# A change to a kernel

A Trainium2 kernel in raw Bass. Each change is traced through the code before it is run; then its result is given, and at the end why.

## The inputs

The reference program's inputs, by name, type and shape:

~~~text
x: float32 [12500, 64]
src: int32 [212500]
dst: int32 [212500]
edge_attr_16: float32 [212500, 16]
L0_gnn_enc_W: float32 [64, 64]
L0_gnn_enc_b: float32 [64]
L0_gnn_msg_W1: float32 [3, 144, 64]
L0_gnn_msg_b1: float32 [3, 64]
L0_gnn_msg_W2: float32 [3, 64, 64]
L0_gnn_msg_b2: float32 [3, 64]
L0_gnn_gru_Wih: float32 [3, 64, 192]
L0_gnn_gru_Whh: float32 [3, 64, 192]
L0_gnn_gru_bih: float32 [3, 192]
L0_gnn_gru_bhh: float32 [3, 192]
L0_gnn_ro_W1: float32 [64, 64]
L0_gnn_ro_b1: float32 [64]
L0_gnn_ro_W2: float32 [64, 64]
L0_gnn_ro_b2: float32 [64]
~~~

## The kernel

This version passes the check below. Parts that the changes do not touch are left out, as marked.

~~~python
import concourse.bass as bass
from concourse import mybir
from contextlib import ExitStack
F32 = mybir.dt.float32
BF16 = mybir.dt.bfloat16
I32 = mybir.dt.int32
U32 = mybir.dt.uint32
U8 = mybir.dt.uint8
ALU = mybir.AluOpType
ACT = mybir.ActivationFunctionType
AX = mybir.AxisListType
LAYERS = 3
HID = 64
EDGE_DIM = 16
NODES = 12500
EDGES = 212500
EDGE_TILES = 8
STEP = EDGE_TILES * 128
STEPS = -(-EDGES // STEP)
WINDOW = 96
KEDGE = WINDOW + 1 + EDGE_DIM
GROUP = 4
GROUPS = STEPS // GROUP
BLOCKS = 2
RUN = EDGE_TILES // BLOCKS
PAIR = 2 * HID
HOT = WINDOW + 2
LOADS = 16 * (1 + GROUP)
REACH = 48
AHEAD = 22
ROWS = BLOCKS * REACH
LOOP_STEPS = 8
LOOPS = STEPS // LOOP_STEPS
CHUNK = 468
CPART = CHUNK // 4
CHUNKS = -(-NODES // CHUNK)
LOOPED = CHUNKS - 1
HALF = LOOP_STEPS // 2
NPAD = CHUNKS * CHUNK
NWIN = NPAD + WINDOW
MAX_PASSES = NODES // WINDOW + 1
LAST_NODES = NODES - (CHUNKS - 1) * CHUNK
LAST_PARTS = -(-LAST_NODES // 8) * 2
NLAST = (CHUNKS - 1) * CHUNK + LAST_PARTS * 4
END_PARTS = 96
END = NLAST - 2 * END_PARTS
SPANS = [(c * CHUNK, CHUNK // 4, 4) for c in range(CHUNKS - 1)] + [((CHUNKS - 1) * CHUNK, (END - (CHUNKS - 1) * CHUNK) // 4, 4), (END, END_PARTS, 2)]
FAST_CHUNKS = len(SPANS)
END_STAGES = [[(FAST_CHUNKS - 1, j) for j in range(LOOP_STEPS)],
              [(FAST_CHUNKS - 1, 0), (FAST_CHUNKS - 2, 5), (FAST_CHUNKS - 1, 1), (FAST_CHUNKS - 1, 2), (FAST_CHUNKS - 2, 6),
               (FAST_CHUNKS - 1, 3), (FAST_CHUNKS - 1, 4), (FAST_CHUNKS - 2, 7), (FAST_CHUNKS - 1, 5), (FAST_CHUNKS - 1, 6), (FAST_CHUNKS - 1, 7)]]
GATHER_SLOTS = LOOP_STEPS
EARLY = 2
LATE = (CHUNKS - 1) * CHUNK
LATE_BLOCKS = 3
LATE_ROWS = (NLAST - LATE) // LATE_BLOCKS
QUARTER = STEP // 4
LATE_HOTS = 4 * LATE_BLOCKS
LAST_EDGES = EDGES - (STEPS - 1) * STEP
LAST_TILES = -(-LAST_EDGES // 128)
LAST_ROWS = LAST_EDGES - (LAST_TILES - 1) * 128
assert STEPS == GROUP * GROUPS and LAST_TILES == RUN + 1
SHORT = 16 * (EDGE_TILES - LAST_TILES)
CREDIT = GATHER_SLOTS
ROW_SLOTS = 7
ROW_BYTES = 4 * HID
SINGLE_TILE = EDGE_TILES - 1
SP_ROWS = 64
PIECES = 4
AHEAD_OF = 5
PIECE = (128 - SP_ROWS) // PIECES
SINGLE_SEMS = 4
SINGLES = GROUPS - 1
PAIRS = CHUNKS // 2
X_PIECES = [(0, 1), (1, 4), (4, 9), (9, 14)]
ENC_PAIRS = PAIRS + 1
UNITS = 2 * ENC_PAIRS
STAGES = 4
# ... lines 79 to 85 stand in the diff
PACKS = -(-EDGES // PACK)
PACK_PAD = -(-PACKS // GROUP) * GROUP
PACK_SINGLES = 48
MORE_EVERY = 16
MORE_AT = 9
MORE = PACK_SINGLES * GROUP // MORE_EVERY
PACK_ROW_STEPS = PACK_SINGLES + MORE
PACK_AHEAD = 26
PACK_RATE = NODES * PACK / EDGES
PACK_SLACK = 40.0
OUTSIDE = 5000
SHIFTS = 5
QUARTERS = 4
WIDE = QUARTER + (1 << SHIFTS)
LOWS = (0, 9, 25, 41)
OPENS = tuple(QUARTER * q + low for q, low in enumerate(LOWS))
PASS_WIDE = tuple(QUARTER + sum(1 << j for j in range(k + 1, SHIFTS)) for k in range(SHIFTS))
MOVES_AT = tuple(sum(-(-wide // 4) * 4 for wide in PASS_WIDE[:k]) for k in range(SHIFTS + 1))
EVEN_PASSES = 3
FILLED = PACK - OPENS[-1]
MOST = tuple((OPENS[q] + WIDE - 1, LOWS[q] + WIDE - QUARTER - 1) for q in range(QUARTERS - 1)) + ((PACK, LOWS[-1] + WIDE - QUARTER - 1),)
LEAST = ((OPENS[1], LOWS[1]), (OPENS[2], PACK_AHEAD), (OPENS[3], LOWS[3]), (PACK, PACK - STEP))
WHOLE_LEAST = len(MOST) + len(LEAST) - 1
BATCH = 128 // QUARTERS
BATCHES = -(-PACKS // BATCH)
PACK_ROWS = BATCHES * BATCH
BATCH_GROUPS = 6
FIRST_JOB = 1
PREP_SLOTS = 6
PREP_OPS = 24
PAIR_JOBS = EDGE_DIM // 2
JOBS = 1 + PAIR_JOBS
BATCH_OPS = PREP_OPS + 2 + JOBS * SHIFTS
BATCH_TURNS = 1 + JOBS
INT_WIDE = 2 * WIDE + 2
ATTR_SLOTS = 4
PACKED_ALL = 16 * BATCHES * QUARTERS * (2 + PAIR_JOBS)
assert PREP_SLOTS + 2 * JOBS == GROUP * BATCH_GROUPS and FIRST_JOB + BATCHES * BATCH_GROUPS <= GROUPS - 4
assert OPENS[2] == 537 and MOST[1][1] < REACH and MOST[-1][1] - PACK_AHEAD < REACH and PASS_WIDE[0] + 1 <= WIDE
assert MOVES_AT[EVEN_PASSES] <= 1024 and MOVES_AT[SHIFTS] - MOVES_AT[EVEN_PASSES] <= 1024
PIECE_PACKS = 25
PIECES_ALL = -(-PACKS // PIECE_PACKS)
PAIRED = PACKS // 2
STEPS_OF = (STEPS, PACKS, PACKS)
GROUPS_OF = (GROUPS, PACK_PAD // GROUP, PACK_PAD // GROUP)
FIRST_STEP = (0, STEPS, STEPS + PACKS)
FIRST_GROUP = (0, GROUPS, GROUPS + PACK_PAD // GROUP)
ALL_GROUPS = sum(GROUPS_OF)
SINGLES_OF = (SINGLES, PACK_SINGLES, PACK_SINGLES)
FIRST_SINGLE = (0, SINGLES, SINGLES + PACK_ROW_STEPS)
PACK_START = [-int(-(end + PACK_SLACK) // PACK_RATE) for end in [CHUNK * (c + 1) for c in range(LOOPS)] + [END]]
assert PACK_START[LOOPS - 2] + LOOP_STEPS <= PACK_START[LOOPS - 1] == PACKS - 4 and PACK_START[LOOPS] == PACKS - 2
assert all(b - a in (7, 8) for a, b in zip(PACK_START[:LOOPS - 1], PACK_START[1:LOOPS - 1]))
GRU_OPS = 6
NORM_OPS = 9
EPS = 1e-5
def build(nc, io):
    with ExitStack() as ctx:
        def sb(name, shape, dt=F32):
            return ctx.enter_context(nc.sbuf_tensor(name, shape, dt))
        def sem(name):
            return ctx.enter_context(nc.semaphore(name))
        p_tab = [nc.dram_tensor(f"p_tab{l}", [NPAD, HID], F32).ap() for l in range(LAYERS)]
# ... lines 149 to 173 left out
        w1_edges = sb("w1_edges", [128, LAYERS, EDGE_TILES * HID])
# ... lines 175 to 218 left out
        x_halves = sums[:, 0:ENC_PAIRS * CHUNK]
        idx_all = sb("idx_all", [128, STEPS, EDGE_TILES], U32)
# ... lines 221 to 223 left out
        dst_steps = sums[0:STEPS // 2, ENC_PAIRS * CHUNK:ENC_PAIRS * CHUNK + 2 * STEP].bitcast(I32).rearrange("p (j e) -> p j e", j=2)
# ... lines 225 to 240 left out
        raw_nodes = zr[0:GROUPS, 0:128].bitcast(I32)
# ... lines 242 to 302 left out
        free = ENC_PAIRS * CHUNK + 2 * STEP
# ... lines 304 to 320 left out
        moves_ps = [bank[0][:, BLOCKS * PAIR:], bank[4][:, BLOCKS * PAIR:]]
        move_of = [moves_ps[k >= EVEN_PASSES].bitcast(U8)[:, at:at + PASS_WIDE[k]]
                   for k, at in enumerate([MOVES_AT[k] - MOVES_AT[EVEN_PASSES] * (k >= EVEN_PASSES) for k in range(SHIFTS)])]
        node_ps = [bank[0][:, 0:BLOCKS * PAIR], bank[4][:, 0:BLOCKS * PAIR]]
        fold_ps = sum_ps[:, 0:WINDOW]
        spots_ps = sum_ps[:, 256:256 + HOT]
        row_ps = sum_ps[:, 256 + HOT:257 + HOT]
        count_ps = sum_ps[0:34, 128:128 + WINDOW]
        pack_row_ps = sum_ps[:, 257 + HOT:258 + HOT]
        loop_ps = count_ps[0:EDGE_DIM]
        consts = sem("consts")
        dst_in = sem("dst_in")
        steps_in = sem("steps_in")
        weights_in = sem("weights_in")
        extremes = sem("extremes")
        reduced = sem("reduced")
        ranges_ps = sem("ranges_ps")
        setup = sem("setup")
        vw_ps = sem("vw_ps")
        vw_sb = sem("vw_sb")
        zero_rows = sem("zero_rows")
        zeroed = sem("zeroed")
        cleared = sem("cleared")
        sums_clear = sem("sums_clear")
        state_in = sem("state_in")
        nodes_in = [sem(f"nodes_in{s}") for s in range(2)]
        bias_ready = sem("bias_ready")
        enc_bias_ps = sem("enc_bias_ps")
        enc_bias = sem("enc_bias")
        idx_all_in = sem("idx_all_in")
        first_in = sem("first_in")
        first_done = sem("first_done")
        rel_stored = sem("rel_stored")
        apart_done = sem("apart_done")
        prepared = sem("prepared")
        edges_in = [sem(f"edges_in{s}") for s in range(2)]
        rows_in = [sem(f"rows_in{s}") for s in range(2)]
        ahead_in = [sem(f"ahead_in{s}") for s in range(2)]
        windows_clear = sem("windows_clear")
        shifted = sem("shifted")
        ranged = sem("ranged")
        bias_rows = sem("bias_rows")
        hot_t_made = sem("hot_t_made")
        mixed = sem("mixed")
        with_edge = sem("with_edge")
        joined = sem("joined")
        masked = sem("masked")
        folded = sem("folded")
        spread_out = sem("spread_out")
        kept = sem("kept")
        counted = sem("counted")
        in_psum = sem("in_psum")
        enc_in = sem("enc_in")
        x_in = [sem(f"x_in{q}") for q in range(len(X_PIECES))]
        w1_ps = sem("w1_ps")
        w1_sb = sem("w1_sb")
        enc_projected = sem("enc_projected")
        enc_staged = sem("enc_staged")
        stored = [sem(f"stored{s}") for s in range(STAGES)]
        idx_first_in = sem("idx_first_in")
        ahead = [sem(f"ahead{s}") for s in range(PRE)]
        idx_in = [sem(f"idx_in{h}") for h in range(2)]
# ... lines 383 to 388 stand in the diff
        act_singles = [sem(f"act_singles{s}") for s in range(SINGLE_SEMS)]
        early_in = sem("early_in")
        slots_clear = sem("slots_clear")
        late_in = sem("late_in")
        late_ready = sem("late_ready")
        late_mixed = sem("late_mixed")
        late_added = sem("late_added")
        hot_t_ready = sem("hot_t_ready")
        hot_ready = sem("hot_ready")
        flipped = sem("flipped")
        pick_ready = sem("pick_ready")
        combined = sem("combined")
        added = sem("added")
        msg_ready = sem("msg_ready")
        scattered = sem("scattered")
        summed = sem("summed")
        windows = sem("windows")
        window_step = sem("window_step")
        pass_read = sem("pass_read")
        chunk_h_in = sem("chunk_h_in")
        chunk_in = sem("chunk_in")
        enc_ps = sem("enc_ps")
        enc_h = sem("enc_h")
        gates_ps = sem("gates_ps")
        zr_ready = sem("zr_ready")
        gru = sem("gru")
        n_ready = sem("n_ready")
        h_kept = sem("h_kept")
        projected = sem("projected")
        staged = sem("staged")
        hid_ps = sem("hid_ps")
        hid_ready = sem("hid_ready")
        y_ps = sem("y_ps")
        xr_in = sem("xr_in")
        norm = sem("norm")
        sd_ready = sem("sd_ready")
        out_done = sem("out_done")
        pairs_in = sem("pairs_in")
        measures = sem("measures")
        next_in = sem("next_in")
        next_made = sem("next_made")
        starts_in = sem("starts_in")
        loops_in = sem("loops_in")
        loop_ready = sem("loop_ready")
        attrs_in = [sem(f"attrs_in{s}") for s in range(2)]
        looped = sem("looped")
        loop_steps = sem("loop_steps")
        ints_in = sem("ints_in")
        plane_in = [sem(f"plane_in{s}") for s in range(ATTR_SLOTS)]
        press = sem("press")
        packed = sem("packed")
        packed_whole = sem("packed_whole")
        turns = sem("turns")
        pack_idx_in = sem("pack_idx_in")
        piece_in = [sem(f"piece_in{s}") for s in range(2)]
        remasked = sem("remasked")
        pack_nodes_in = sem("pack_nodes_in")
        pack_offsets_made = sem("pack_offsets_made")
        loop_pre = sem("loop_pre")
        loop_act = sem("loop_act")
        loop_added = sem("loop_added")
        def done(k):
            return k + (CREDIT + 1)
# ... lines 452 to 468 left out
        def enc_rows(table, i):
            rows = table.rearrange("(c p j) f -> p c (j f)", p=CPART, j=4)
            return rows[:, i::ENC_PAIRS]
# ... lines 472 to 556 left out
        def single_rows(eng, kind, l, m, first, n, landed):
# ... lines 558 to 562 left out
            for at in range(first, first + n, PIECE):
                row = offsets_row(l, m)
                here = row_starts[row:row + 1, at:at + PIECE]
                starts = nc.values_load_multi_w_load_instructions(
                    here, engines=(kind,), min_val=0, max_val=(NODES - 1) * ROW_BYTES,
                    skip_runtime_bounds_check_because="src holds nodes, and a row of the table is as long as the factor")[1]
# ... lines 569 to 579 left out
            if l:
                return packed_stages(m)
            i, j = m // LOOP_STEPS, m % LOOP_STEPS
            if i == 0:
                return []
            if i < LOOPS - 1:
                return [(i - 1, j)]
            if j < HALF:
                return [(i - 1, 2 * j), (i - 1, 2 * j + 1)]
            return ([(i, 0), (i, 1), (i, 2)], [(i, 3), (i, 4), (i, 5)], [(i, 6), (i, 7), (i + 1, 0), (i + 1, 1), (i + 1, 2)],
                    [(i + 1, 3), (i + 1, 4)])[j - HALF]
        def packed_stages(m):
            if m >= PACKS - 4:
                return ([(LOOPS - 1, 0), (LOOPS - 1, 1), (LOOPS - 1, 2)], [(LOOPS - 1, 3), (LOOPS - 1, 4), (LOOPS - 1, 5), (LOOPS, -1)],
                        [(LOOPS - 1, 6), (LOOPS - 1, 7), (LOOPS, 0), (LOOPS, 1), (LOOPS, 2)],
                        [(LOOPS, 3), (LOOPS, 4), (LOOPS + 1, -1)])[m - PACKS + 4]
            due = [(c, m - PACK_START[c]) for c in range(LOOPS)]
            return [(c, j) for c, j in due if -1 <= j < LOOP_STEPS]
        def last_of(l, c):
            if l:
                return FIRST_STEP[l] + (PACK_START[c] if c <= LOOPS else PACKS) - 1
            return (8 * c + 7 if c < LOOPS - 1 else STEPS - HALF - 1 if c == LOOPS - 1 else
                                STEPS - HALF if c == LOOPS else STEPS - 1)
        def nth(l, c):
            return c + l * FAST_CHUNKS
        def wide(c):
            return SPANS[c][1] * SPANS[c][2]
        def span_rows(table, c):
            at, p, each = SPANS[c]
            return table[at:at + p * each].rearrange("(p j) f -> p j f", j=each)
        def nodes_of(c):
            return slice(SPANS[c][0], SPANS[c][0] + wide(c))
        def loops_of(c):
            return (zr_ps if c < FAST_CHUNKS - 1 else bank[4][:, BLOCKS * PAIR:])[0:HID]
        def results_of(c):
            return (bank[0] if c == LOOPS else n_ps)[0:SPANS[c][1], 0:SPANS[c][2] * HID]
        def group_bases(eng, kind, l, g):
            starts = pack_starts if l else base_i[:]
            return nc.values_load_multi_w_load_instructions(
                starts[0:1, GROUP * g:GROUP * (g + 1)], engines=(kind,), min_val=0, max_val=NODES,
                skip_runtime_bounds_check_because="a first destination of a step, at most NODES")[1]
        def parts(c):
            return LAST_PARTS if isinstance(c, int) and c == CHUNKS - 1 else CPART
        def chunk_rows(table, c, n=CPART):
            rows = table.rearrange("(c p j) f -> c p j f", p=CPART, j=4)
            return rows[bass.ds(c, 1), 0:n].rearrange("o p j f -> (o p) j f")
        enc_ps_of = [sum_ps, zr_ps, n_ps, pq_ps]
        fused_ps = [work_ps[:, 512 * l:512 * (l + 1)] for l in range(LAYERS)]
        def pq_view(ps, n=CPART):
            return ps[0:n, :].rearrange("p (j t f) -> p j t f", j=4, t=2)
        block = ctx.enter_context(nc.Block())
        @block.sync
        def _(sp):
            sp.dma_start(enc_wt[HID:128], io["enc_wt"]).then_inc(enc_in, 16)
            sp.dma_start(w1_nodes[HID:128], io["w1_nodes"]).then_inc(enc_in, 16)
            for q in range(len(X_PIECES)):
                piece = slice(X_PIECES[q][0] * CHUNK, X_PIECES[q][1] * CHUNK)
                sp.dma_start(x_halves[:, piece], io["x_halves"][:, piece]).then_inc(x_in[q], 16)
            sp.dma_start(idx_all[:, 0:PRE, :], io["src"][:, 0:PRE, :]).then_inc(idx_first_in, 16)
            for u in range(UNITS):
                i, s = u % ENC_PAIRS, u % STAGES
                halves = 2 if i + ENC_PAIRS < CHUNKS else 1
                table = p_tab[0] if u < ENC_PAIRS else q_tab[0][0:NPAD, :]
# ... lines 643 to 662 stand in the diff
                             first_rel.rearrange("r (s b p) -> r s b p", s=2, b=BLOCKS)[:, :, b]).then_inc(rel_stored, 16)
            sp.wait_ge(zeroed, 1)
            sp.dma_start(q_tab[0][NPAD:NWIN, :], zeros[0:WINDOW, 0:HID]).then_inc(zero_rows, 16)
            for l in range(1, LAYERS):
                sp.dma_start(q_tab[l][NLAST:NWIN, :].rearrange("(p j) f -> p j f", j=2),
                             zeros[0:(NWIN - NLAST) // 2, 0:2 * HID].rearrange("p (j f) -> p j f", j=2)).then_inc(zero_rows, 16)
            passes, slow = load_flags(sp)
            def lead(l, m, k, g, s):
                if s % HALF == 0:
                    h = s // HALF
                    sp.wait_ge(added, done(k) - (HALF + 1))
                    settle(sp)
                    sp.dma_start(idx[h][:], io["src"][:, bass.ds(m, HALF), :]).then_inc(idx_in[h], 16)
            def front(l, m, k, g, s):
                s = s % 2
                if isinstance(m, int) and m == 0:
                    all_stored(sp, l)
                sp.wait_ge(combined, slot_free(k))
                settle(sp)
                sp.dma_start(pick[s][WINDOW + 1:KEDGE, :].rearrange("f (t p) -> f t p", p=128),
                             io["edge_s"][bass.ds(m, 1)].rearrange("o (t f) p -> f (o t) p", f=EDGE_DIM)).then_inc(edge_in[s], 16)
                base = sp.value_load(base_i[0:1, bass.ds(m, 1)], min_val=0, max_val=NODES)
                sp.dma_start(source[0:WINDOW, l, s, :], q_tab[l][bass.ds(base, WINDOW), :]).then_inc(edge_in[s], 16)
            def end_pass(l, w, k):
                sp.sem_inc(pass_read, 1)
                sp.wait_ge(windows, (passes + 1) * l + w + 2)
                settle(sp)
            def end_passes(l):
                sp.wait_ge(windows, (passes + 1) * (l + 1) + 1)
                settle(sp)
            def chunk_begin(l, c):
                pass
            def chunk_stage(l, j, c, last):
                if l == LAYERS - 1 and j == 2:
                    sp.wait_ge(norm, c * NORM_OPS + 1)
                    settle(sp)
                    sp.dma_start(x_rows[0:parts(c)], chunk_rows(io["x_pad"], c, parts(c))).then_inc(xr_in, 16)
            sp.wait_ge(cleared, ONES)
            sp.wait_ge(zero_rows, 16 * LAYERS)
            sp.wait_ge(rel_stored, 16 * BLOCKS)
            def group_inputs(l, n, g):
                if n >= 2:
                    sp.wait_ge(mixed, begun(n - 1))
                count = min(GROUP, STEPS_OF[l] - GROUP * g)
                here = (pack_edges[GROUP * g:GROUP * g + count].rearrange("s q p -> q s p") if l else
                        io["edge_k"][g].rearrange("q (s p) -> q s p", p=128))
                sp.dma_start(attrs[n % 2][:, 0:count], here).then_inc(edges_in[n % 2], 16)
                first, wide = GROUP * 128 * g, count * 128
                rels = pack_rel_tab if l else rel_tab
                for b in range(BLOCKS):
                    sp.dma_start(hot_rows[n % 2][REACH * b:REACH * (b + 1), 0:wide],
                                 rels[b:b + 1, first:first + wide].to_broadcast([REACH, wide])).then_inc(rows_in[n % 2], 16)
                if l == 0:
                    if n == 1:
                        sp.wait_ge(next_made, 1)
                    if n >= 2:
                        sp.wait_ge(looped, n - 1)
                    sp.dma_start(edge_major[n % 2].rearrange("p b f g -> p (b f g)"), io["edge_m"][g]).then_inc(attrs_in[n % 2], 16)
            def ints_load(batch):
                if batch:
                    sp.wait_ge(turns, turned_by(batch - 1, 0))
                    sp.wait_ge(packed_whole, 16 * 2 * QUARTERS * batch)
                sp.dma_start(ints, io["dst_packs"][batch]).then_inc(ints_in, 16)
# ... lines 726 to 730 left out
            def piece_load(q, part):
# ... lines 732 to 739 left out
                if part < BLOCKS:
                    sp.dma_start(idx_all[:, first:end, half].bitcast(I32),
# ... lines 742 to 801 left out
                        if g - 1 < SINGLES_OF[l]:
                            single_rows(sp, mybir.EngineType.SP, l, GROUP * (g - 1) + GROUP - 1, 0, SP_ROWS, sp_singles)
                        if l == 0:
                            batch, at = job(g - 1)
                            if batch and at == 0:
                                ints_load(batch)
                            if batch is not None and at >= 2:
                                plane_load(batch, 2 * at - 3)
                                plane_load(batch, 2 * at - 2)
                        for q in range(PIECES_ALL):
                            at_l, at_g = piece_loaded_at(q)
                            if l == at_l and 0 <= g - at_g < 2 * BLOCKS:
                                piece_load(q, g - at_g)
                        if l == 0 and g == GROUPS - 4:
                            sp.wait_ge(press, BATCH_OPS * BATCHES)
                            sp.wait_ge(packed, PACKED_ALL)
                            sp.dma_start(pack_nodes[0:PACK_SINGLES], pack_src_t[GROUP - 1:GROUP * PACK_SINGLES:GROUP, STEP - 128:STEP]).then_inc(pack_nodes_in, 16)
                            sp.dma_start(pack_nodes[PACK_SINGLES:PACK_ROW_STEPS], pack_src_t[MORE_AT:MORE_EVERY * MORE:MORE_EVERY, STEP - 128:STEP]).then_inc(pack_nodes_in, 16)
                            for m in range(EARLY):
                                sp.dma_start(src_seen[m], pack_src_t[m:m + 1, :].to_broadcast([LATE_ROWS, STEP])).then_inc(early_in, 16)
                        group_inputs(l, n0 + g, g)
                        group_windows(l, n0 + g, g)
                        if more_singles(l, GROUP * g + 1):
                            single_rows(sp, mybir.EngineType.SP, l, GROUP * g + 1, 0, SP_ROWS // 2, sp_singles)
                        if l == LAYERS - 1:
                            for c in rows_due(g):
                                fast_rows(c)
                        if l == 0 and g % 2:
                            shift_counts(g // 2 - 1)
                            chunk_nodes(g // 2 + 1)
                    if l == 0:
                        shift_counts(LOOPED - 1)
                        shift_counts(LOOPED)
                for c in range(1, FAST_CHUNKS):
                    if all(c not in rows_due(g) for g in range(2, GROUPS_OF[LAYERS - 1])):
                        fast_rows(c)
            with sp.Else():
                for l in range(LAYERS):
                    run_slow(sp, l, passes, lead, front, None, None, chunk_begin, chunk_stage, end_pass, end_passes)
        @block.gpsimd
        def _(pool):
            nc.gpsimd.memset(ident[:], 1.0).then_inc(consts, 1)
            nc.gpsimd.iota(iota_i[:], pattern=[[1, HOT]], base=-1, channel_multiplier=0)
            nc.gpsimd.iota(row_i[:], pattern=[[0, 1]], base=0, channel_multiplier=1)
            final = (LOOPS - 1) * LOOP_STEPS
            nc.gpsimd.iota(stair_i[:, 0:final], pattern=[[CHUNK, LOOPS - 1], [0, LOOP_STEPS]], base=0, channel_multiplier=0)
            for first, end, node in ((final, final + HALF, (LOOPS - 1) * CHUNK), (final + HALF, final + HALF + 1, LOOPS * CHUNK),
                                     (final + HALF + 1, STEPS, END)):
                nc.gpsimd.iota(stair_i[:, first:end], pattern=[[0, end - first]], base=node, channel_multiplier=0)
            nc.gpsimd.iota(rungs_i[:], pattern=[[WINDOW, MAX_PASSES]], base=0, channel_multiplier=0)
            pool.wait_ge(consts, 1)
            nc.gpsimd.affine_select(out=ident[:], in_=ident[:], compare_op=ALU.is_equal, fill=0.0, base=0,
                                    pattern=[[-1, 128]], channel_multiplier=1).then_inc(consts, 1)
            pool.dma_start(enc_w[HID:128, :], io["enc_W"]).then_inc(weights_in, 16)
            pool.dma_start(enc_b[HID:128, :], io["enc_b"]).then_inc(weights_in, 16)
            pool.dma_start(w2t_b2[:], io["w2t_b2"]).then_inc(weights_in, 16)
            pool.dma_start(wih[:], io["wih"]).then_inc(weights_in, 16)
            pool.dma_start(bias_zr[:], io["bih"][0:128, :]).then_inc(weights_in, 16)
            pool.dma_start(bias_hzr[:], io["bhh"][0:128, :]).then_inc(weights_in, 16)
            pool.dma_start(bias_in[:], io["bih"][128:192, :]).then_inc(weights_in, 16)
            pool.dma_start(bias_hn[HID:128, :], io["bhh"][128:192, :]).then_inc(weights_in, 16)
            pool.dma_start(ro_w1[HID:128, :], io["ro_W1"]).then_inc(weights_in, 16)
            pool.dma_start(ro_b1[:], io["ro_b1"]).then_inc(weights_in, 16)
# ... lines 865 to 871 stand in the diff
            pool.wait_ge(consts, 2)
            ones = (pick[0][WINDOW:128, :], msg[0][:], pick[1][WINDOW:128, :], msg[1][:], hid[HID:HID + 1, :])
            for n, rows in enumerate(ones):
                if n:
                    pool.wait_ge(cleared, n)
                nc.gpsimd.memset(rows, 1.0).then_inc(cleared, 1)
            nc.gpsimd.memset(state[0:HID, :], 0.0).then_inc(cleared, 1)
            pool.wait_ge(idx_first_in, 16)
            for s in range(STAGES):
                pool.wait_ge(stored[s], 16 * len(range(s, ENC_PAIRS, STAGES)))
            for m in range(PRE):
                for t in range(gathers_of(0, m)):
                    pool.indirect_dma_start(
                        out=p_src[m][:, t, :], out_offset=None, in_=p_tab[0][0:NODES, :],
                        in_offset=bass.IndirectOffsetOnAxis(ap=idx_all[:, m, t:t + 1], axis=0)).then_inc(ahead[m], 16)
            passes, slow = load_flags(pool)
            def lead(l, m, k, g, s):
                h = s // HALF
                if s % HALF == 0:
                    pool.wait_ge(idx_in[h], arrivals(k, s, 16, LOOP_STEPS))
                pool.wait_ge(added, slot_free(k, GATHER_SLOTS))
                settle(pool)
                short = isinstance(m, int) and m == STEPS - 1
                for t in range(LAST_TILES if short else EDGE_TILES):
                    rows = LAST_ROWS if short and t == LAST_TILES - 1 else 128
                    pool.indirect_dma_start(
                        out=p_src[s][0:rows, t, :], out_offset=None, in_=p_tab[l][0:NODES, :],
                        in_offset=bass.IndirectOffsetOnAxis(ap=idx[h][0:rows, s % HALF, t:t + 1], axis=0)).then_inc(gathered[s], 16)
            def end_pass(l, w, k):
                pool.wait_ge(added, done(k))
                settle(pool)
                each = 16 * EDGE_TILES * STEPS // GATHER_SLOTS
                pool.inc_swdge_sem(gathered, [each] * (GATHER_SLOTS - 1) + [each - SHORT], mode="sub")
                pool.sem_inc(pass_read, 1)
            with pool.If(slow == 0):
                pool.wait_ge(idx_all_in, 16)
                for l in range(LAYERS):
                    if l:
                        pool.wait_ge(stored[0], 32 * (FAST_CHUNKS * (l - 1) + CHUNKS - 1) + ENC_STORED)
                        pool.wait_ge(slots_clear, EARLY * l)
                    if l == 1:
                        pool.wait_ge(pack_idx_in, 16 * BLOCKS * (PIECES_ALL - 1))
                    for m in range(0 if l else PRE, STEPS_OF[l]):
                        k, r = FIRST_STEP[l] + m, (FIRST_STEP[l] + m) % ROW_SLOTS
                        if l == 1 and m == PIECE_PACKS * (PIECES_ALL - 1):
                            pool.wait_ge(pack_idx_in, 16 * BLOCKS * PIECES_ALL)
                        if k >= ROW_SLOTS:
                            pool.wait_ge(joined, k - ROW_SLOTS + 1)
                        if early(l, m):
                            for t in range(gathers_of(l, m)):
                                pool.indirect_dma_start(
                                    out=p_src[r][:, t, :], out_offset=None, in_=p_tab[l][0:LATE, :],
                                    in_offset=bass.IndirectOffsetOnAxis(ap=idx_all[:, m, t:t + 1], axis=0),
                                    bounds_check=LATE - 1, oob_is_err=False).then_inc(gathered[r], 16)
                            continue
                        if m == (EARLY if l else PRE):
                            all_stored(pool, l, FAST_CHUNKS)
                        for t in range(gathers_of(l, m)):
                            rows = LAST_ROWS if l == 0 and m == STEPS - 1 and t == LAST_TILES - 1 else 128
                            pool.indirect_dma_start(
                                out=p_src[r][0:rows, t, :], out_offset=None, in_=p_tab[l][0:NODES, :],
                                in_offset=bass.IndirectOffsetOnAxis(ap=idx_all[0:rows, m, t:t + 1], axis=0)).then_inc(gathered[r], 16)
            with pool.Else():
                for m in range(PRE):
# ... lines 936 to 941 left out
        def _(pe):
# ... lines 943 to 946 left out
            for u in range(UNITS):
                i, t = u % ENC_PAIRS, u // ENC_PAIRS
# ... lines 949 to 951 left out
                if u == FUSED_AFTER:
                    pe.wait_ge(weights_in, 16 * WEIGHTS)
# ... lines 954 to 1044 left out
            def mix(k):
# ... lines 1046 to 1064 left out
                nc.tensor.matmul(edge_ps[k % 2], attrs[n % 2][:, s, :], w1_edges[:, l, :], start=True, stop=True)
# ... lines 1066 to 1086 left out
                if l == LAYERS - 1:
                    pe.wait_ge(hid_ready, c)
                for ps, g in ((zr_ps, 0), (n_ps, 2 * HID)):
                    nc.tensor.matmul(ps[:, 0:wide(c)], gate_w[:, l, g:g + 128], state[:, nodes_of(c)], start=True, stop=False)
            def late_gates(l, c):
                w = wide(c)
                if l == 0:
                    pe.wait_ge(staged, nth(l, c))
                    pe.wait_ge(enc_h, LOOPS + 1)
                pe.wait_ge(chunk_in, nth(l, c) + 1)
                if l:
                    pe.wait_ge(loop_added, nth_loop(l, c) + 1)
                for ps, g in ((zr_ps, 0), (n_ps, 2 * HID)):
                    end = nc.tensor.matmul(ps[:, 0:w], sum_w[:, l, g:g + 128], chunk_sum[:, 0:w], start=(l == 0), stop=(l > 0))
                if l == 0:
                    pe.wait_ge(shifted, 16 * (c + 1))
                    for ps, g in ((zr_ps, 0), (n_ps, 2 * HID)):
                        end = nc.tensor.matmul(ps[:, 0:w], gate_w[:, l, g:g + 128], state[:, nodes_of(c)], start=False, stop=True)
                end.then_inc(gates_ps, 1)
            def fast_chunk(l, c, j):
                n, w, here, (_, p, each) = nth(l, c), wide(c), nodes_of(c), SPANS[c]
                if j == -1:
                    if c < FAST_CHUNKS - 1:
                        pe.wait_ge(staged, min(n, (LAYERS - 1) * FAST_CHUNKS))
                        if l == LAYERS - 1:
                            pe.wait_ge(hid_ready, c)
                    else:
                        pe.wait_ge(joined, last_of(l, c) + 1)
                    nc.tensor.matmul(loops_of(c)[:, 0:w], loop_w[:, l - 1, :], state[:, here], start=True, stop=True).then_inc(loop_pre, 1)
                if j == 0:
                    if n:
                        pe.wait_ge(staged, min(n, (LAYERS - 1) * FAST_CHUNKS))
                    if l == LAYERS - 1 and c:
                        pe.wait_ge(norm, (c - 1) * NORM_OPS + 4)
                    if l == 0:
                        first, end = here.start, NLAST if c == LOOPS else here.stop
                        pe.wait_ge(nodes_in[c % 2], 16 * (c // 2 + 1))
                        nc.tensor.matmul(n_ps[HID:128, 0:end - first], enc_w[HID:128, :], state[HID:128, first:end],
                                         start=True, stop=True).then_inc(enc_ps, 1)
                        pe.wait_ge(enc_h, c + 1)
                        pe.wait_ge(shifted, 16 * (c + 1))
                    pe.wait_ge(chunk_in, n + 1)
                    if l:
                        pe.wait_ge(loop_added, nth_loop(l, c) + 1)
                    for ps, g in ((zr_ps, 0), (n_ps, 2 * HID)):
                        nc.tensor.matmul(ps[:, 0:w], gate_w[:, l, g:g + 128], state[:, here], start=True, stop=False)
                        end = nc.tensor.matmul(ps[:, 0:w], sum_w[:, l, g:g + 128], chunk_sum[:, 0:w], start=False, stop=True)
                    end.then_inc(gates_ps, 1)
                if j == 3:
                    pe.wait_ge(gru, GRU_OPS * (n + 1))
                    if l < LAYERS - 1:
                        hn = state[:, here].rearrange("q (p j) -> q j p", j=each)
                        for q in range(each):
                            end = nc.tensor.matmul(zr_ps[0:p, q * PAIR:(q + 1) * PAIR], hn[HID:128, q, :],
                                                   w1_nodes[HID:128, l + 1, :], start=True, stop=True)
                        end.then_inc(projected, 1)
                    else:
                        nc.tensor.matmul(zr_ps[0:HID, 0:w], ro_w1[HID:128, :], state[HID:128, here],
                                         start=True, stop=True).then_inc(hid_ps, 1)
                if j == 4 and l == LAYERS - 1:
                    pe.wait_ge(hid_ready, c + 1)
                    hv = hid[:, 0:w].rearrange("q (p j) -> q j p", j=each)
                    for q in range(each):
# ... lines 1150 to 1155 stand in the diff
                    if l == 1:
                        pe.wait_ge(loop_ready, 1)
                    mix(k0)
                    for m in range(steps):
                        if m:
                            spread_step(k0 + m - 1)
                        if m + 1 < steps:
                            mix(k0 + m + 1)
                        for c, j in chunk_stages(l, m):
                            fast_chunk(l, c, j)
                    if l:
                        early_gates(l, FAST_CHUNKS - 1)
                    spread_step(k0 + steps - 1)
                    late_gates(l, FAST_CHUNKS - 1)
                    for j in (3, 4):
                        fast_chunk(l, FAST_CHUNKS - 1, j)
            with pe.Else():
                pe.sem_inc(flipped, CREDIT)
                pe.sem_inc(combined, CREDIT)
                pe.sem_inc(scattered, CREDIT)
                pe.sem_inc(projected, 1)
                pe.sem_inc(hid_ps, 1)
                pe.wait_ge(vw_sb, LAYERS + 1)
                for l in range(LAYERS):
                    if l == LAYERS - 1:
                        pe.wait_ge(staged, CHUNKS * l + 1)
                    run_slow(pe, l, passes, lead, front, back, None, chunk_begin, chunk_stage)
        @block.scalar
        def _(act):
            act.wait_ge(w1_ps, 1)
            act.wait_ge(zeroed, 2)
            for h in range(2):
                half = slice(h * HID, (h + 1) * HID)
                last = nc.scalar.copy(enc_w1[half, h, :], pq_ps[half, 0:2 * HID])
            last.then_inc(w1_sb, 1)
            for u in range(UNITS):
                act.wait_ge(enc_projected, u + 1)
                if u >= STAGES:
                    act.wait_ge(stored[u % STAGES], 16 * (u // STAGES))
                nc.scalar.copy(enc_stage[u % STAGES].rearrange("p h j f -> p j h f"),
                               enc_ps_of[u % STAGES][0:CPART, :].rearrange("p (j h f) -> p j h f", j=4, h=2)).then_inc(enc_staged, 1)
                if u == FUSED_AFTER:
                    act.wait_ge(setup, 1)
                    for l in range(LAYERS):
                        act.wait_ge(vw_ps, l + 1)
                        nc.scalar.copy(sum_w[:, l, 0:3 * HID], fused_ps[l][:, 0:3 * HID])
                        nc.scalar.copy(gate_w[WINDOW - HID:HID, l, 0:3 * HID], fused_ps[l][WINDOW - HID:HID, 4 * HID:7 * HID])
                        nc.scalar.copy(count_w[HID:HID + 1, l, :], fused_ps[l][HID:HID + 1, 4 * HID:7 * HID]).then_inc(vw_sb, 1)
            passes, slow = load_flags(act)
            act.wait_ge(cleared, ONES)
            act.wait_ge(bias_ready, 1)
            def lead(l, m, k, g, s):
                s = s % 2
                act.wait_ge(flipped, done(k))
                act.wait_ge(combined, slot_free(k))
                nc.scalar.copy(pick[s][0:WINDOW, :], hott_ps[0:WINDOW, :]).then_inc(pick_ready, 1)
            def back(l, m, k, g, s):
                s = s % 2
                act.wait_ge(added, done(k))
                act.wait_ge(scattered, slot_free(k))
                nc.scalar.activation(msg[s][:, :, 0:HID], pre[s][:], ACT.Relu).then_inc(msg_ready, 1)
            def chunk_begin(l, c):
                n, w = before(l, c), 4 * parts(c)
# ... lines 1219 to 1387 left out
        def _(dve):
# ... lines 1389 to 1402 left out
            nc.vector.memset(sums[:, ENC_PAIRS * CHUNK:ENC_PAIRS * CHUNK + 2 * STEP], 0.0).then_inc(sums_clear, 1)
# ... lines 1404 to 1511 left out
            dve.wait_ge(weights_in, 16 * WEIGHTS)
# ... lines 1513 to 1525 left out
            def clear_halves():
                dve.wait_ge(enc_projected, UNITS)
                for i in range(2):
                    nc.vector.memset(sums[:, ENC_PAIRS // 2 * CHUNK * i:ENC_PAIRS // 2 * CHUNK * (i + 1)], 0.0).then_inc(sums_clear, 1)
# ... lines 1530 to 1713 left out
            def landed(k):
                return 16 * sum(gathers_of(*where(j)) for j in range(k % ROW_SLOTS, k + 1, ROW_SLOTS) if j >= PRE)
            def edge_sums(k):
# ... lines 1717 to 1719 left out
                if k < PRE:
# ... lines 1721 to 1822 left out
            with dve.If(slow == 0):
# ... lines 1824 to 1858 left out
                dve.wait_ge(nodes_raw, 16)
                all_stored(dve, 0, FAST_CHUNKS)
                nc.vector.tensor_scalar(offsets, raw_nodes, float(ROW_BYTES), None, ALU.mult).then_inc(offsets_made, 1)
# ... lines 1862 to 1927 left out
def kernel(**inputs):
# ... lines 1929 to 1939 left out
    src = pad(a["src"], padded)[place]
# ... lines 1941 to 1943 left out
    after = place[..., RUN - 1] + 1
# ... lines 1945 to 1957 left out
    w1_edges = np.zeros((LAYERS, EDGE_TILES, EDGE_DIM, EDGE_TILES, HID), np.float32)
    for t in range(EDGE_TILES):
        w1_edges[:, t, :, t, :] = w1[:, 2 * HID:]
# ... lines 1961 to 1965 left out
    arrays = {
        "x_t": x.T,
        "x_pad": x,
        "x_halves": np.concatenate([pad(x, 2 * ENC_PAIRS * CHUNK)[:ENC_PAIRS * CHUNK].T, pad(x, 2 * ENC_PAIRS * CHUNK)[ENC_PAIRS * CHUNK:].T], 0),
        "src": src.transpose(2, 0, 1, 3).reshape(128, STEPS, EDGE_TILES),
        "src_single": src[GROUP - 1::GROUP, BLOCKS - 1, :, RUN - 1],
# ... lines 1972 to 1976 left out
        "src_flat": pad(a["src"], PACK_PAD * PACK),
        "dst_packs": np.concatenate([pad(a["src"], whole)[spots[:, :, :WIDE]], pad(a["dst"], whole, NODES)[spots],
# ... lines 1979 to 1991 left out
        "w1_edges": w1_edges.reshape(LAYERS, BLOCKS, RUN, EDGE_DIM, EDGE_TILES, HID).transpose(1, 3, 2, 0, 4, 5).reshape(128, LAYERS, EDGE_TILES * HID),
# ... lines 1993 to 2002 left out
    io = {}
    for name, v in arrays.items():
        arrays[name] = v = np.ascontiguousarray(v)
        dt = U32 if name == "src" else I32 if name.startswith("dst") or name.startswith("src_") else F32
        if name == "src":
            arrays[name] = v = v.view(np.uint32)
        io[name] = nc.dram_tensor(f"in_{name}", v.shape, dt, kind="ExternalInput").ap()
# ... lines 2010 to 2013 left out
~~~

## The check

Each version is built for the chip and then run in the instruction-level simulator with its race detector on. The run must end, and the outputs must be finite and agree with the reference within bounds. A version can fail by a data race, a semaphore race, a deadlock, NaN or inf, wrong values, a read of memory that it has not written, or a refusal by the build. The simulator fills memory that was never written with NaN and refuses most reads of bytes that still belong to an earlier tile.

## Change 1, to the kernel above

~~~diff
--- before.py
+++ after.py
@@ -79,7 +79,7 @@
 ENC_STORED = 16 * UNITS // STAGES
 FUSED_AFTER = PAIRS + 1
 PRE = 4
-WEIGHTS = 16
+WEIGHTS = 15
 ONES = 6
 assert CHUNKS == 2 * PAIRS + 1 and LOOPED == LOOPS
 PACK = 1080
@@ -383,6 +383,7 @@
         edge_in = [sem(f"edge_in{s}") for s in range(2)]
         pace = sem("pace")
         gathered = [sem(f"gathered{s}") for s in range(GATHER_SLOTS)]
+        w1_edges_in = sem("w1_edges_in")
         nodes_raw = sem("nodes_raw")
         offsets_made = sem("offsets_made")
         sp_singles = [sem(f"sp_singles{s}") for s in range(SINGLE_SEMS)]
@@ -643,20 +644,18 @@
                 sp.wait_ge(enc_staged, u + 1)
                 settle(sp)
                 sp.dma_start(enc_rows(table, i), enc_stage[s][:, 0:halves].rearrange("p h j f -> p h (j f)")).then_inc(stored[s], 16)
-                if u == 1:
+                if u == ENC_PAIRS - 1:
                     sp.dma_start(dst_steps, io["dst_steps"]).then_inc(steps_in, 16)
-                if u == 4:
                     sp.dma_start(dst_i[:], io["dst"]).then_inc(dst_in, 16)
-                if u == 7:
                     sp.dma_start(first_i, io["dst_first"]).then_inc(first_in, 16)
-                if u == ENC_PAIRS:
-                    sp.dma_start(idx_all[:, PRE:, :], io["src"][:, PRE:, :]).then_inc(idx_all_in, 16)
-                    sp.dma_start(raw_nodes, io["src_single"]).then_inc(nodes_raw, 16)
                     pairs = bass.AP(io["dst_flat"].tensor, io["dst_flat"].offset, [[2 * PACK, PAIRED + 1], [1, 2 * PACK + RUN]])
                     sp.dma_start(pair_dst, pairs).then_inc(pairs_in, 16)
                     srcs = io["src_flat"][0:2 * PACK * (PAIRED + 1)].rearrange("(p e) -> p e", e=2 * PACK)
                     sp.dma_start(pair_src[0].bitcast(I32), srcs[:, 0:first_src]).then_inc(pairs_in, 16)
                     sp.dma_start(pair_src[1].bitcast(I32), srcs[:, first_src:]).then_inc(pairs_in, 16)
+                    sp.dma_start(w1_edges[:], io["w1_edges"]).then_inc(w1_edges_in, 16)
+                    sp.dma_start(idx_all[:, PRE:, :], io["src"][:, PRE:, :]).then_inc(idx_all_in, 16)
+                    sp.dma_start(raw_nodes, io["src_single"]).then_inc(nodes_raw, 16)
             sp.wait_ge(first_done, 1)
             for b in range(BLOCKS):
                 sp.dma_start(rel_tab[b].rearrange("(r s p) -> r s p", s=2, p=128),
@@ -865,7 +864,6 @@
             pool.dma_start(ro_w2b[:], io["ro_w2b"]).then_inc(weights_in, 16)
             for s in range(2):
                 pool.dma_start(source[WINDOW:KEDGE, :, s, :], io["w1_edge"]).then_inc(weights_in, 16)
-            pool.dma_start(w1_edges[:], io["w1_edges"]).then_inc(weights_in, 16)
             pool.wait_ge(setup, 1)
             pool.dma_start(gate_w[HID:128, :, 0:2 * HID], io["whh"][:, :, 0:2 * HID]).then_inc(weights_in, 16)
             pool.dma_start(gate_w[HID:128, :, 3 * HID:4 * HID], io["whh"][:, :, 2 * HID:3 * HID]).then_inc(weights_in, 16)
@@ -1150,6 +1148,7 @@
                         end = nc.tensor.matmul(results_of(c)[:, q * HID:(q + 1) * HID], hv[:, q, :], ro_w2b[:],
                                                start=True, stop=True)
                     end.then_inc(y_ps, 1)
+            pe.wait_ge(w1_edges_in, 16)
             with pe.If(slow == 0):
                 for l in range(LAYERS):
                     k0, steps = FIRST_STEP[l], STEPS_OF[l]
~~~

### Trace

1. Hunks in order.
 - `WEIGHTS` goes from 16 to 15.
 - One semaphore, `w1_edges_in`, is added.
 - On SP, the loads of `dst_steps`, `dst_i` and `first_i` move from `u == 1`, `4`, `7` to `u == ENC_PAIRS - 1`. The pair loads, `idx_all[:, PRE:, :]` and `raw_nodes` move there from `u == ENC_PAIRS`. A load of `w1_edges[:]` joins them.
 - The Pool load of `w1_edges[:]` goes.
 - PE gains `pe.wait_ge(w1_edges_in, 16)` before its `If`.

2. Constants: `CHUNKS` = ceil(12500/468) = 27, `PAIRS` = 13, `ENC_PAIRS` = 14, `UNITS` = 28, `FUSED_AFTER` = 14. The new trigger is u = 13; the old late trigger was u = 14.

3. Does 15 match the remaining increments of `weights_in`? The loads are `enc_w`, `enc_b`, `w2t_b2`, `wih`, `bias_zr`, `bias_hzr`, `bias_in`, `bias_hn`, `ro_w1`, `ro_b1` (10), `ro_w2b` (11), `source` twice (13) and `gate_w` twice (15). The full total is 240 = 16 * 15. PE and DVE wait for all of it, so no early arrival can stand in for another load.

4. Does each `w1_edges` read follow its load? The load adds 16 once to its own semaphore. The printed reader is `nc.tensor.matmul(edge_ps[k % 2], attrs[n % 2][:, s, :], w1_edges[:, l, :], ...)` inside `mix`, first called under `pe.If(slow == 0)`. The wait stands before that branch. The Trainium skill's DMA page says that the full 16 means all data landed, so this read is ordered. Shape is [128, 3, 512] on both sides in F32, a plain copy, legal on SP.

5. Can the later loads starve an engine that SP needs? At u = 13 SP waits for `enc_staged` 14. ACT supplies it after units 0 to 13, before the `u == FUSED_AFTER` branch where it waits for `setup` and `vw_ps`. PE's wait on `weights_in` also starts only at u = 14. The chain through Pool's `setup` wait therefore does not hold back the u = 13 loads.

6. Could ACT's opening `act.wait_ge(zeroed, 2)` need `steps_in`? The passing version issued `dst_steps` after `enc_staged` reached 2, and ACT cannot stage before that wait. Hence `zeroed` did not depend on the load. The same argument covers units 0 to 4 for `dst_in` and 0 to 7 for `first_in`.

7. Could PE wait between units 8 and 13 for work derived from those inputs? Such a wait would close a cycle: PE needs a reduction, DVE needs `dst_in`, SP needs unit 13. Lines 949 to 951 and 954 onward are left out. The printed ACT loop has no such wait. This stays open, with no printed cycle.

8. Do the destinations collide? `x_halves` ends at column 6552, while `dst_steps` takes 6552 to 8600. `free` starts at 8600. The printed memset covers exactly 6552 to 8600, and that region's load keeps its `steps_in` increment. `idx_all[:, PRE:, :]` starts at step 4, outside the first load's steps 0 to 3.

9. Does moving from u = 14 to u = 13 lose an order? The old place implied `enc_staged` 15, the new one 14. `raw_nodes` lies in `zr[0:GROUPS, 0:128]`, and `pair_src[1]` and `first_i` are views whose definitions are left out. If PE issues the fused work before projecting unit 14, the old place also followed `setup`, so an alias used before `setup` would lose its cover. No printed line writes or reads those bytes in that window.

10. Do later consumers still see complete loads? `idx_all_in`, `nodes_raw`, `pairs_in`, `steps_in`, `dst_in` and `first_in` keep their counts, one place of issue each and their own semaphores. Completion order among the DMAs is not relied on. `sp.wait_ge(first_done, 1)` comes after the loop, so `first_i` has already been issued, and Pool's `idx_all_in` wait stays.

11. Space and semaphores: no tensor is added. The printed list stays below the 256 on the core, of which some are reserved, and one more likely fits.

12. The riskiest printed access is the `w1_edges` matmul, closed by the full-count wait on its new semaphore. The exact weights total closes the removed Pool load. What remains is an unseen alias or an unseen PE wait before unit 13. The forecast is a pass, with a race or hang as the residue.

Verdict before the run: it passes the check (chance of passing: 72 in 100).

### Result

The version passed the check.

## Why change 1 passed

A near version deadlocked:

~~~text
DeadlockException: Deadlock detected!
simulate(): machine quiescent with 52 timeline(s) still parked — deadlock:
  core 0 I-110469: parked on SemWait { wait: SyncWait { sync_type: semaphore, id: 106, ant_name: Some("ranges_ps"), wait_mode: sem_ge_imm, wait_value: Some(1), wait_reg: None }, receive_overhead_ns: 7 }
  core 0 I-110: parked on SemWait { wait: SyncWait { sync_type: semaphore, id: 154, ant_name: Some("enc_staged"), wait_mode: sem_ge_imm, wait_value: Some(15), wait_reg: None }, receive_overhead_ns: 0 }
[cut]
~~~

From that version to this one:

~~~diff
--- before.py
+++ after.py
@@ -80,5 +80,5 @@
 FUSED_AFTER = PAIRS + 1
 PRE = 4
-WEIGHTS = 16
+WEIGHTS = 15
 ONES = 6
 assert CHUNKS == 2 * PAIRS + 1 and LOOPED == LOOPS
@@ -384,4 +384,5 @@
         pace = sem("pace")
         gathered = [sem(f"gathered{s}") for s in range(GATHER_SLOTS)]
+        w1_edges_in = sem("w1_edges_in")
         nodes_raw = sem("nodes_raw")
         offsets_made = sem("offsets_made")
@@ -653,4 +654,5 @@
                     sp.dma_start(pair_src[0].bitcast(I32), srcs[:, 0:first_src]).then_inc(pairs_in, 16)
                     sp.dma_start(pair_src[1].bitcast(I32), srcs[:, first_src:]).then_inc(pairs_in, 16)
+                    sp.dma_start(w1_edges[:], io["w1_edges"]).then_inc(w1_edges_in, 16)
                     sp.dma_start(idx_all[:, PRE:, :], io["src"][:, PRE:, :]).then_inc(idx_all_in, 16)
                     sp.dma_start(raw_nodes, io["src_single"]).then_inc(nodes_raw, 16)
@@ -1147,4 +1149,5 @@
                                                start=True, stop=True)
                     end.then_inc(y_ps, 1)
+            pe.wait_ge(w1_edges_in, 16)
             with pe.If(slow == 0):
                 for l in range(LAYERS):
~~~

The easiest place to break is the count on `weights_in`. Taking the `w1_edges` load off Pool leaves 15 loads that increment it: eleven from `enc_w` to `ro_w2b`, two into `source`, two into `gate_w`. They total 240, which is 16 * `WEIGHTS` with `WEIGHTS = 15`.

The near version kept `WEIGHTS = 16`, so the wait asked for 256 with only 240 to come. At `u == FUSED_AFTER`, which is 14, PE executes `pe.wait_ge(weights_in, 16 * WEIGHTS)`. Unit 14 is then never projected, ACT cannot stage it, and the wait for `enc_staged` 15 in the message stays parked; that is SP's `sp.wait_ge(enc_staged, u + 1)` at u = 14. The parked `ranges_ps` wait is likely downstream of PE too, but its owner and producer are not printed.

The rule comes from the code: a wait for a full total is met only if that many increments exist.

The near version also had no `w1_edges` load, so `mix` would have read unwritten bytes (not run, since it stopped earlier). Here SP loads them with `w1_edges_in`, and `pe.wait_ge(w1_edges_in, 16)` stands ahead of every `mix`. The Trainium skill's DMA page says that the full 16 means all data has landed.

On a chip. No chip run of this version is shown, and a pass in the simulator leaves that open.

The trace in hindsight. The forecast was right. Step 3 decided it: ten loads to `ro_b1`, eleven with `ro_w2b`, thirteen with `source`, fifteen with `gate_w`, total 240. Step 4 closed the moved read. Recounted, 14 * 468 = 6552 and adding 2048 gives 8600, as step 8 says.

Steps 7 and 9 rested on left-out lines. The near run already had the loads at unit 13, and a wait for `enc_staged` 15 was reached, so SP got past unit 13; the cycle doubted in step 7 does not occur. The pass settles the alias doubt of step 9 for the simulator only.

To carry over. When a load moves off a semaphore that is waited on for a full total, recount every remaining increment against that total. Then find a new wait on the moved load ahead of its first reader.
